# A change to a kernel

A Trainium2 kernel in raw Bass. Each change is traced through the code before it is run; then its result is given, and at the end why.

## The inputs

From the reference program:

~~~python
kernel_name = 'mk_perceiver_d1_seqx_r2_d00bf1'
~~~

The reference program's inputs, by name, type and shape:

~~~text
x: float32 [1, 512, 512]
ctx_1024: float32 [1, 8192, 512]
L0_xattn_Wq: float32 [512, 512]
L0_xattn_bq: float32 [512]
L0_xattn_Wk: float32 [512, 512]
L0_xattn_bk: float32 [512]
L0_xattn_Wv: float32 [512, 512]
L0_xattn_bv: float32 [512]
L0_xattn_Wo: float32 [512, 512]
L0_xattn_bo: float32 [512]
L0_attn_W_Q: float32 [512, 512]
L0_attn_W_K: float32 [512, 512]
L0_attn_W_V: float32 [512, 512]
L0_attn_W_O: float32 [512, 512]
L0_attn_q_ln_w: float32 [32]
L0_attn_q_ln_b: float32 [32]
L0_attn_k_ln_w: float32 [32]
L0_attn_k_ln_b: float32 [32]
L0_attn_sparse_W_V: float32 [16, 32, 128]
L0_attn_sparse_W_O: float32 [16, 128, 32]
L0_ffn_Wg: float32 [512, 8]
L0_ffn_W1: float32 [8, 512, 1024]
L0_ffn_b1: float32 [8, 1024]
L0_ffn_W2: float32 [8, 1024, 512]
L0_ffn_b2: float32 [8, 512]
~~~

## The kernel

This version passes the check below. Parts that the changes do not touch are left out, as marked.

~~~python
from contextlib import ExitStack
import concourse.bass as bass
from concourse import mybir
F32 = mybir.dt.float32
F32R = mybir.dt.float32r
BF16 = mybir.dt.bfloat16
U32 = mybir.dt.uint32
ALU = mybir.AluOpType
ACT = mybir.ActivationFunctionType
AX = mybir.AxisListType
P = 128
D = 512
DC = D // P
N = 512
NT = N // P
# ... lines 16 to 18 left out
KT = CH // P
H = 16
HD = D // H
HG = P // HD
G = H // HG
SCALE = HD ** -0.5
EPS = 1e-5
KEEP = 128
TOPM = 128
E = 8
# ... lines 29 to 31 left out
STK = 3 * HD
SPILL = 7
# ... lines 34 to 36 left out
BLOCKS = NCH // 2
PER_BLOCK = G * NT * 2
ITEMS = ([("k", 0), ("k", 1)]
# ... lines 40 to 42 left out
MROW = STK
class Ctx:
    pass
def f32(ap):
    return ap.bitcast(F32)
def allocators(nc, stack, tag):
    def sb(name, shape, dt=F32):
        return stack.enter_context(nc.sbuf_tensor(f"{tag}_{name}", shape, dt))
    def pb(name, shape, dt=F32):
        return stack.enter_context(nc.psum_tensor(f"{tag}_{name}", shape, dt))
    def sem(name):
        return stack.enter_context(nc.semaphore(f"{tag}_{name}"))
# ... lines 55 to 60 left out
        mm = pe.matmul(out, left, right, start=(n == 0), stop=(n == 3 * len(a) - 1))
# ... lines 62 to 64 left out
    raw = c.raw[i % 2]
# ... lines 66 to 72 left out
    two = slice(2 * w, 2 * w + 2)
# ... lines 74 to 81 left out
        sb, pb, _ = allocators(nc, stack, "prep")
        def sem(name):
            c.spent.append(nc.alloc_semaphore(name=f"prep_{name}"))
            return c.spent[-1]
# ... lines 86 to 88 left out
        std = sb("std", [P, NT])
        rstd = sb("rstd", [P, NT])
        h = sb("h", [P, NT, D])
        hT = sb("hT", [P, DC, N])
        tp = [pb(f"tp{i}", [P, N]) for i in range(2)]
# ... lines 94 to 96 left out
        s_stats, s_var, s_std, s_rstd, s_h = sem("stats"), sem("var"), sem("std"), sem("rstd"), sem("h")
        s_tp, s_hT, s_q, s_qT, s_qhi, s_qlo, s_whi, s_wlo = (
            sem(n) for n in ("tp", "hT", "q", "qT", "qhi", "qlo", "whi", "wlo"))
        block = stack.enter_context(nc.Block())
        @block.sync
        def _(sp):
            def weights(name):
                return c.dram[name].rearrange("(k p) o -> p k o", p=P)
            sp.dma_start(c.x[:, :, :], c.dram["x"].rearrange("(t p) d -> p t d", p=P)).then_inc(x_in, 16)
            sp.dma_start(w_raw["wq"][:, :, :], weights("WqT")).then_inc(wq_in, 16)
            sp.dma_start(c.raw[0][:, :, :], c.dram["ctx"][0]).then_inc(c.ctx_in[0], 16)
            sp.dma_start(w_raw["wk"][:, :, :], weights("WkT")).then_inc(wk_in, 16)
            sp.dma_start(c.raw[1][:, :, :], c.dram["ctx"][1]).then_inc(c.ctx_in[1], 16)
            sp.dma_start(w_raw["wv"][:, :, :], weights("WvT")).then_inc(wv_in, 16)
            for w in range(2):
                store_keys(sp, c, 0, w, 2 * w + 2)
            sp.wait_ge(small_in, 48)
        @block.gpsimd
        def _(pool):
            pool.memset(c.ident[:, :], 0.0).then_inc(s_ident, 1)
            pool.wait_ge(s_ident, 1)
            pool.affine_select(out=c.ident[:, :], in_=c.ident[:, :], compare_op=ALU.not_equal, fill=1.0,
                               base=0, pattern=[[-1, P]], channel_multiplier=1).then_inc(s_ident, 1)
            pool.memset(c.ones[:, :], 1.0).then_inc(s_const, 1)
            pool.wait_ge(s_const, 1)
            split_chunk(pool, c, 0)
            split_chunk(pool, c, 1)
            pool.wait_ge(s_whi, 2)
            pool.tensor_tensor(c.wv_lo[:, :, :], w_raw["wv"][:, :, :], f32(c.wv_hi[:, :, :]), ALU.subtract).then_inc(s_const, 1)
# ... lines 126 to 147 left out
        def _(dve):
            dve.wait_ge(x_in, 16)
            layer_norm(dve, c.x, h, stats, mv, std, rstd, s_stats, s_var, s_std, s_rstd, s_h)
            dve.wait_ge(s_whi, 1)
            dve.tensor_tensor(c.wk_lo[:, :, :], w_raw["wk"][:, :, :], f32(c.wk_hi[:, :, :]), ALU.subtract).then_inc(s_wlo, 1)
            for g in range(G):
                dve.wait_ge(s_qT, g + 1)
                dve.tensor_copy(c.q_hi[:, g, :], h[:, g, :]).then_inc(s_qhi, 1)
                dve.wait_ge(s_qhi, g + 1)
                dve.tensor_tensor(c.q_lo[:, g, :], h[:, g, :], f32(c.q_hi[:, g, :]), ALU.subtract).then_inc(s_qlo, 1)
            for g in range(G):
                dve.wait_ge(c.k_hi_done, g + 1)
                dve.scalar_tensor_tensor(out=c.k_lo[:, g, :], in0=c.proj[g % 2][:, :], scalar=c.bk[:, g:g + 1],
                                         in1=f32(c.k_hi[0][:, g, :]), op0=ALU.add, op1=ALU.subtract).then_inc(c.k_lo_done, 1)
# ... lines 162 to 202 left out
def project_context(nc, c):
# ... lines 204 to 215 left out
        at, end = begun(i), min(begun(i + 1), WHOLE * (len(ITEMS) * KT - FIRST))
# ... lines 217 to 222 left out
    with ExitStack() as stack:
        sb, pb, _ = allocators(nc, stack, "ctx")
        used = []
        def sem(name):
            used.append(nc.alloc_semaphore(name=f"ctx_{name}"))
            return used[-1]
        hi, lo, k_hi, k_lo, proj = c.hi, c.lo, c.k_hi, c.k_lo, c.proj
# ... lines 230 to 233 left out
        best = sb("best", [P, H * NT, BLOCKS])
        dif = pb("dif", [P, 2 * CH])
        tot = [pb(f"tot{i}", [P, 2 * CH]) for i in range(2)]
        s_out, k_hi_done, k_lo_done = c.s_out, c.k_hi_done, c.k_lo_done
        v_done, s_pair, s_dif, s_size, s_tot, s_max, s_best, s_stack = (
            sem(n) for n in ("v_done", "pair", "dif", "size", "tot", "max", "best", "stack"))
# ... lines 240 to 243 left out
        block = stack.enter_context(nc.Block())
# ... lines 245 to 248 left out
        def _(sp):
# ... lines 250 to 259 left out
            for o in range(4 * len(ITEMS)):
# ... lines 261 to 266 left out
                w, two = at // 2, slice(at - 1, at + 1)
# ... lines 268 to 282 left out
        def _(pool):
            def pairs(m):
                pool.wait_ge(k_hi_done, 8 * (m + 1))
                if m >= 2:
                    pool.wait_ge(s_tot, PER_BLOCK * (m - 1))
                even, odd = f32(k_hi[0][:, :, :]), f32(k_hi[1][:, :, :])
                pool.tensor_tensor(k_sum[m % 2][:, :, :], even, odd, ALU.add).then_inc(s_pair, 1)
                pool.tensor_tensor(k_dif[m % 2][:, :, :], even, odd, ALU.subtract).then_inc(s_pair, 1)
            for i in range(2, len(ITEMS)):
                if i % 4 == 2 and i > 2:
                    pairs(i // 4)
                split_chunk(pool, c, i)
        @block.tensor
        def _(pe):
            def project(o, begin, end):
                kind, n = ITEMS[o // 4]
# ... lines 299 to 307 left out
                cols = slice(at * P, at * P + P)
# ... lines 309 to 317 left out
            def scores(i, out, keys, done):
                m, g, t, half = place(i)
                for r in range(2):
                    rows = slice(HD * (2 * half + r), HD * (2 * half + r) + HD)
# ... lines 322 to 345 left out
        def _(act):
            def evacuate(o):
                kind, n = ITEMS[o // 4]
                at, bank = o % 4, proj[o % 2][:, :]
# ... lines 350 to 372 left out
        def _(dve):
            def low(o):
                kind, n = ITEMS[o // 4]
# ... lines 376 to 402 left out
def stack_copies(engine, stacks, part, place, s_copy):
    for j in range(HG):
        src, dst = part[HD * j:HD * j + HD, :, :], stacks[HD * place:HD * place + HD, j::HG, :]
        if engine.engine == mybir.EngineType.SP:
            engine.dma_start(f32(dst), src).then_inc(s_copy, 16)
        elif engine.engine == mybir.EngineType.Activation:
            engine.activation(dst, src, ACT.Copy).then_inc(s_copy, 1)
        else:
            engine.tensor_copy(dst, src).then_inc(s_copy, 1)
def attend_context(nc, c):
    CHUNKS = 3
    PER_G = NCH * KT
    TILES = G * PER_G
    SLOTS = 6
    PAIRS = 3
# ... lines 418 to 426 left out
    with ExitStack() as stack:
        sb, pb, sem = allocators(nc, stack, "att")
        kst = [sb(f"kst{b}", [STK + 2, HG, CH], F32R) for b in range(CHUNKS)]
        val = [sb(f"val{b}", [P, KT, P]) for b in range(CHUNKS)]
        pr = sb("pr", [P, SLOTS, HG, N])
        tot = [sb(f"tot{b}", [P, HG, N]) for b in range(2)]
        rs = sb("rs", [P, N])
        whole = sb("whole", [P, N])
        sc = [pb(f"sc{s}", [P, 2 * N]) for s in range(PAIRS)]
        o, den = pb("o", [P, N]), pb("den", [P, N])
        k_in = [sem(f"k_in{b}") for b in range(CHUNKS)]
        v_in = [sem(f"v_in{b}") for b in range(CHUNKS)]
        s_ones, s_sc, s_exp, s_pv, s_add, s_sum, s_whole = (
            sem(n) for n in ("ones", "sc", "exp", "pv", "add", "sum", "whole"))
        s_rs, s_norm, s_out = sem("rs"), sem("norm"), sem("out")
        s_row = [sem(f"row{half}") for half in range(2)]
        shift_hi = sb("shift_hi", [P, H, NT], F32R)
        stats = sb("stats", [P, NT, 6])
        mv = sb("mv", [P, NT, 2])
        std = sb("std", [P, NT])
        rstd = sb("rstd", [P, NT])
# ... lines 448 to 454 stand in the diff
        s_shift, s_turned = sem("shift"), sem("turned")
        shift = c.yT[:, 0, :].rearrange("p (t w) -> p t w", w=P)
        stage, s_stage = c.yT[:, 1, :], sem("stage")
        parts = shift.rearrange("p t (j w) -> p j t w", w=HD)
        def turn(pe, out):
            for t in range(NT):
                mm = pe.transpose(out[:, t * P:(t + 1) * P], shift[:, t, :], c.ident[:, :])
            mm.then_inc(s_turned, 1)
        def take_row(engine, h, bank, done):
            j = h % HG
            src, dst = bank[HD * j:HD * j + 2, 0:N], c.stacks[MROW:MROW + 2, h, :]
            if engine.engine == mybir.EngineType.Activation:
                engine.activation(dst, src, ACT.Copy).then_inc(done, 1)
            else:
                engine.tensor_copy(dst, src).then_inc(done, 1)
        def weigh(engine, g):
# ... lines 471 to 492 stand in the diff
                pool.memset(f32(kst[b][MROW:MROW + 2, :, :]), 1.0).then_inc(s_ones, 1)
            pool.wait_ge(s_ones, CHUNKS)
            pool.wait_ge(bo_in, 16)
            for t in range(NT):
                pool.tensor_tensor(c.x[:, t, :], c.x[:, t, :], c.yT[:, 2, :], ALU.add).then_inc(s_bo, 1)
            pool.wait_ge(s_bo, NT)
            for g in range(G - 1):
                if g:
                    pool.wait_ge(s_out, g)
                pool.wait_ge(s_stage, g + 1)
                for h in range(HG * (g + 1), HG * (g + 2)):
                    take_row(pool, h, stage, s_row[0])
                    pool.wait_ge(s_row[0], HG // 2 + h - HG + 1)
# ... lines 506 to 513 stand in the diff
                g, chunk, b = m // NCH, m % NCH, m % CHUNKS
                if m >= CHUNKS:
                    sp.wait_ge(s_sc, 2 * KT * (m - CHUNKS + 1))
                for row, part in ((0, 0), (1, 1), (2, 0)):
                    sp.dma_start(f32(kst[b][HD * row:HD * row + HD, :, :]),
                                 c.k_dram[chunk, g, part].rearrange("(j d) k -> d j k", j=HG)).then_inc(k_in[b], 16)
                if m >= CHUNKS:
                    sp.wait_ge(s_pv, KT * (m - CHUNKS + 1))
                sp.dma_start(val[b][:, :, :], c.v_dram[chunk, g]).then_inc(v_in[b], 16)
                if m == NCH // 2:
                    sp.dma_start(c.yT[:, 2, :], c.dram["bo"].broadcast_to([P, D])).then_inc(bo_in, 16)
                    load_affine(sp, c)
                if NCH <= m < NCH + 2 * len(SELF_WEIGHTS) and m % 2:
                    load_self_weight(sp, c, m // 2 - NCH // 2)
                if m == 2 * NCH:
# ... lines 529 to 535 stand in the diff
            pe.wait_ge(s_shift, 4)
            turn(pe, sc[0])
            pe.wait_ge(s_ones, CHUNKS)
            for half in range(2):
                pe.wait_ge(s_row[half], HG // 2)
            def scores(pair):
                T, s = divmod(pair, 2)
# ... lines 543 to 545 left out
                if T % PER_G == 0 and s == 0 and T:
                    pe.wait_ge(s_row[0], HG // 2 + HG * (T // PER_G))
                if pair >= PAIRS:
                    pe.wait_ge(s_exp, pair - PAIRS + 1)
                for r in range(2):
                    j = 2 * s + r
                    mm = pe.matmul(sc[pair % PAIRS][:, r * N:(r + 1) * N], kst[m % CHUNKS][:, j, at:at + P],
# ... lines 553 to 566 left out
            def sums(b):
                last = (starts + [TILES])[b + 1] - 1
# ... lines 569 to 613 left out
        def _(act):
# ... lines 615 to 617 left out
            for T in range(TILES):
# ... lines 619 to 621 left out
                for s in range(2):
                    act.wait_ge(s_sc, 2 * T + s + 1)
                    act.activation(pr[:, T % SLOTS, 2 * s:2 * s + 2, :],
                                   sc[(2 * T + s) % PAIRS][:, :].rearrange("p (j q) -> p j q", j=2), ACT.Exp,
                                   scale=SCALE).then_inc(s_exp, 1)
# ... lines 627 to 638 left out
        def _(dve):
            def shifts(g):
                heads = slice(HG * g, HG * g + HG)
# ... lines 642 to 652 left out
            def add(T):
# ... lines 654 to 715 left out
def add_and_normalise(nc, c, name, srcT, w, w_in, hT, h):
    with ExitStack() as stack:
        sb, pb, sem = allocators(nc, stack, name)
        stats = sb("stats", [P, NT, 6])
        mv = sb("mv", [P, NT, 2])
        std = sb("std", [P, NT])
        rstd = sb("rstd", [P, NT])
        acc = [pb(f"acc{t}", [P, D]) for t in range(NT)]
        tp = pb("tp", [P, DC, N])
        s_mm, s_x, s_stats, s_var, s_std, s_h, s_tp, s_hT = (
            sem(n) for n in ("mm", "x", "stats", "var", "std", "h", "tp", "hT"))
        block = stack.enter_context(nc.Block())
        @block.tensor
        def _(pe):
            pe.wait_ge(w_in, 16)
            for t in range(NT):
                for k in range(DC):
                    mm = pe.matmul(acc[t][:, :], srcT[:, k, t * P:(t + 1) * P], w[:, k, :],
                                   start=(k == 0), stop=(k == DC - 1))
                mm.then_inc(s_mm, 1)
            for t in range(NT):
                pe.wait_ge(s_h, t + 1)
                for k in range(DC):
                    mm = pe.transpose(tp[:, k, t * P:(t + 1) * P], h[:, t, k * P:(k + 1) * P], c.ident[:, :])
            mm.then_inc(s_tp, 1)
# ... lines 741 to 762 left out
        def _(act):
            for t in range(NT):
                act.wait_ge(s_var, t + 1)
                act.activation(std[:, t:t + 1], std[:, t:t + 1], ACT.Sqrt).then_inc(s_std, 1)
            act.wait_ge(s_tp, 1)
            for k in range(DC // 2, DC):
                act.activation(hT[:, k, :], tp[:, k, :], ACT.Copy).then_inc(s_hT, 1)
            act.wait_ge(s_hT, DC // 2)
# ... lines 771 to 774 left out
def add_up(pool, out, src, room, s_add, done):
    half = src.shape[-1] // 2
    pool.tensor_tensor(room[:, :, 0:half], src[:, :, 0:half], src[:, :, half:], ALU.add).then_inc(s_add, 1)
    while half > 1:
        half, done = half // 2, done + 1
        pool.wait_ge(s_add, done)
        dst = room[:, :, 0:half] if half > 1 else out.unsqueeze(2)
        pool.tensor_tensor(dst, room[:, :, 0:half], room[:, :, half:2 * half], ALU.add).then_inc(s_add, 1)
    return done + 1
def load_mixing(sp, c, s_mm):
    wv, wo = mixing_parts(c)
    for j in range(HG):
        sp.dma_start(wv[HD * j:HD * j + HD, :, :], c.dram["spVT"]).then_inc(c.mix_in, 16)
    sp.wait_ge(s_mm, NT)
    for i in range(2):
        part = c.dram["spOT"][:, HD // 2 * i:HD // 2 * i + HD // 2, :]
        for j in range(2 * HG):
            sp.dma_start(wo[i][H * j:H * j + H, :, :], part).then_inc(c.mix_in, 16)
SELF_WEIGHTS = ("sWqT", "sWkT", "sWvT", "sWoT")
def load_self_weight(sp, c, n):
    w, s_in = ((c.swqT, c.sq_in), (c.swkT, c.sk_in), (c.swvT, c.sv_in), (c.swoT, c.so_in))[n]
    sp.dma_start(w[:, :, :], c.dram[SELF_WEIGHTS[n]].rearrange("(k p) o -> p k o", p=P)).then_inc(s_in, 16)
def load_affine(sp, c):
    for j in range(HG):
        sp.dma_start(c.aff[HD * j:HD * j + HD, :], c.dram["affine"]).then_inc(c.aff_in, 16)
def self_projections(nc, c):
# ... lines 801 to 842 stand in the diff
                for k in range(DC):
                    mm = pe.matmul(out[:, :], c.hT[:, k, t * P:(t + 1) * P], w[:, k, :],
                                   start=(k == 0), stop=(k == DC - 1))
                return mm
# ... lines 847 to 859 stand in the diff
                    pe.wait_ge(c.sk_in, 16)
# ... lines 861 to 936 stand in the diff
        s_v, s_val, s_om, s_bv, s_bo = (sem(n) for n in ("v", "val", "om", "bv", "bo"))
        rs = sb("rs", [P, N])
        held = sb("held", [P, 2, N])
        s_take = sem("take")
        full = [pb(f"full{i}", [P, N]) for i in range(2)]
        rows = pb("rows", [P, N])
# ... lines 943 to 983 stand in the diff
                    at = slice(HD * j, HD * j + HD)
                    pe.matmul(o[at, :], c.sval[:, u, P * g + HD * j:P * g + HD * j + HD], pr[:, T % 2, j, :],
                              start=(u == 0), stop=(u == NT - 1))
                for j in range(HG):
# ... lines 988 to 1000 stand in the diff
                if i % NT == NT - 1 and (i + LEAD) // NT <= H:
                    turn((i + LEAD) // NT - 1)
                if i % STEPS == 0:
                    pe.wait_ge(s_row, HG * (i // STEPS + 1))
                scores(i)
                if i % HG == HG - 1 and i >= 2 * HG - 1:
                    weighted(i // HG - 1)
            weighted(G * NT - 1)
        @block.scalar
# ... lines 1010 to 1023 stand in the diff
                    act.wait_ge(s_pv, T - 1)
                act.wait_ge(s_sc, i + 1)
                act.activation(pr[:, T % 2, i % HG, :], sc[i % 3][:, :], ACT.Exp, scale=SCALE).then_inc(s_exp, 1)
                if i % NT == NT - 1 and (i + LEAD) // NT <= H:
                    to_rows((i + LEAD) // NT - 1)
        @block.gpsimd
        def _(pool):
# ... lines 1031 to 1033 left out
            done = add_up(pool, om[:, 0:HD // 2], wo[0], room, s_om, 0)
            pool.wait_ge(s_om, done)
            done = add_up(pool, om[:, HD // 2:], wo[1], room, s_om, done)
            pool.wait_ge(s_om, done)
            done = add_up(pool, vm[:, :], wv, room, s_om, done)
            pool.wait_ge(s_om, done)
            pool.tensor_scalar(om[:, :], om[:, :], 1.0 / TOPM, None, ALU.mult).then_inc(s_om, 1)
            pool.wait_ge(s_om, done + 1)
            pool.wait_ge(s_bv, 1)
            for j in range(HG):
                rows_ = slice(HD * j, HD * j + HD)
                pool.tensor_scalar(c.mix_bv[rows_, H * j:H * j + H], vm[rows_, :], 1.0 / TOPM, None, ALU.mult).then_inc(s_bv, 1)
                pool.wait_ge(s_bv, 2 + j)
            bo = c.mix_bo
            for half in range(2):
                rows_ = slice(64 * half, 64 * half + 64)
                pool.tensor_copy(bo[rows_, :, :], om[rows_, :].unsqueeze(1).broadcast_to([64, HG, HD])).then_inc(s_bo, 1)
                pool.wait_ge(s_bo, 3 * half + 1)
                pool.affine_select(out=bo[rows_, :, :], in_=bo[rows_, :, :], compare_op=ALU.is_ge, fill=0.0, base=0,
                                   pattern=[[-H, HG], [0, HD]], channel_multiplier=1).then_inc(s_bo, 1)
                pool.wait_ge(s_bo, 3 * half + 2)
                pool.affine_select(out=bo[rows_, :, :], in_=bo[rows_, :, :], compare_op=ALU.is_ge, fill=0.0, base=H - 1,
                                   pattern=[[H, HG], [0, HD]], channel_multiplier=-1).then_inc(s_bo, 1)
# ... lines 1057 to 1104 stand in the diff
        blank = sb("blank", [P, D])
        flat = sb("flat", [P, G, N])
        z = sb("z", [P, 2, N])
        left = sb("left", [P, 2, N])
        top = sb("top", [P, 2, 8])
# ... lines 1110 to 1112 left out
        s_zp, s_z, s_zs, s_y, s_yT = (sem(n) for n in ("zp", "z", "zs", "y", "yT"))
        s_top, s_left, s_flat_act, s_flat_dve = sem("top"), sem("left"), sem("flat_act"), sem("flat_dve")
        s_blank, s_wiped = sem("blank"), sem("wiped")
        block = stack.enter_context(nc.Block())
        def regroup(j, i):
            rows_per_block = N // H
            dst = flat[HD * i:HD * i + HD, :, :].rearrange("d b (t g j) -> d b t g j", g=G, j=HG)[:, :, :, :, j]
            src = c.aoT[HD * j:HD * j + HD, :, :].rearrange("d g (b i t) -> d b i t g", i=HG, t=rows_per_block)[:, :, i, :, :]
# ... lines 1121 to 1137 left out
        def _(pool):
            pool.memset(blank[:, :], 0.0).then_inc(s_blank, 1)
# ... lines 1140 to 1165 left out
        def _(pe):
            pe.wait_ge(s_flat_act, HG * HG // 2)
            pe.wait_ge(s_flat_dve, HG * HG // 2)
            for g in range(G):
                mm = pe.matmul(zp[g // 2][64 * (g % 2):64 * (g % 2) + 64, :], c.mix_bv[:, :], flat[:, g, :], start=True, stop=True)
                if g % 2:
                    mm.then_inc(s_zp, 1)
            for g in range(G):
                pe.wait_ge(s_zs, g // 2 + 1)
                rows = slice(64 * (g % 2), 64 * (g % 2) + 64)
                pe.matmul(yp[g][:, :], c.mix_bo[rows, :, :].rearrange("p j d -> p (j d)"), zs[rows, g // 2, :],
                          start=True, stop=True).then_inc(s_y, 1)
        @block.scalar
        def _(act):
            for j in range(HG // 2):
                for i in range(HG):
                    dst, src = regroup(j, i)
                    act.activation(dst, src, ACT.Copy).then_inc(s_flat_act, 1)
        @block.scalar
        def _(act):
            for g in range(G):
                act.wait_ge(s_y, g + 1)
                act.activation(c.yT[:, g, :], yp[g][:, :], ACT.Copy).then_inc(s_yT, 1)
            act.wait_ge(s_yT, G)
def route(nc, c):
    with ExitStack() as stack:
        sb, pb, sem = allocators(nc, stack, "rt")
        iota = sb("iota", [P, E])
        turn = sb("turn", [P, SPILL])
        earlier = sb("earlier", [P, P])
# ... lines 1196 to 1207 left out
        two = sb("two", [P, NT])
# ... lines 1209 to 1213 left out
        place = sb("place", [P, NT, E])
# ... lines 1215 to 1220 left out
        tp = pb("tp", [P, N])
        s_lg, s_step, s_exp, s_set, s_mask, s_rank, s_score, s_tp, s_scT = (
            sem(n) for n in ("lg", "step", "exp", "set", "mask", "rank", "score", "tp", "scT"))
        s_sub, s_slot, s_owner = sem("sub"), sem("slot"), sem("owner")
        block = stack.enter_context(nc.Block())
        @block.gpsimd
        def _(pool):
            pool.iota(iota[:, :], pattern=[[1, E]], base=0, channel_multiplier=0,
                      allow_small_or_imprecise_dtypes=True).then_inc(s_set, 1)
            pool.iota(turn[:, :], pattern=[[1, SPILL]], base=0, channel_multiplier=0,
                      allow_small_or_imprecise_dtypes=True).then_inc(s_set, 1)
            pool.memset(every[:, :], 1.0).then_inc(s_set, 1)
            pool.iota(c.number[:, :], pattern=[[1, P]], base=0, channel_multiplier=0,
                      allow_small_or_imprecise_dtypes=True).then_inc(s_set, 1)
            pool.wait_ge(s_set, 4)
            pool.affine_select(out=earlier[:, :], in_=every[:, :], compare_op=ALU.is_gt, fill=0.0,
                               base=0, pattern=[[1, P]], channel_multiplier=-1).then_inc(s_set, 1)
# ... lines 1238 to 1257 left out
        def _(act):
            act.wait_ge(s_sub, 1)
            act.activation(ex[:, :, :], ex[:, :, :], ACT.Exp).then_inc(s_exp, 1)
            act.wait_ge(s_tp, 1)
            act.activation(c.scT[:, :], tp[0:E, :], ACT.Copy).then_inc(s_scT, 1)
            act.wait_ge(s_scT, 1)
        @block.vector
        def _(dve):
# ... lines 1266 to 1271 left out
            def wide(ap, n=E):
                return ap.unsqueeze(2).broadcast_to([P, NT, n])
# ... lines 1274 to 1328 left out
    TILES = E + SPILL
    KEPT = TILES - 2
    with ExitStack() as stack:
        sb, pb, sem = allocators(nc, stack, "ex")
        w1, w2 = c.w1, c.w2
        room = f32(c.stacks[:, :, :])
# ... lines 1335 to 1347 left out
        bias = [yp[0][:, :], yp[1][:, :], *halves]
        last = [*halves, tx[:, :, :].rearrange("p k q -> p (k q)"), spare[:, :]]
        s_own, s_bias, s_plus, s_step, s_part, s_turn, s_back, s_last, s_full = (
            sem(n) for n in ("own", "bias", "plus", "step", "part", "turn", "back", "last", "full"))
# ... lines 1352 to 1356 left out
        block = stack.enter_context(nc.Block())
        @block.sync
        def _(sp):
            def rows(tau):
                if tau >= XIN:
                    sp.wait_ge(s_tx, tau - XIN + 1)
                sp.dma_start(xin[tau % XIN], c.rows_dram[tau * P:tau * P + P, :]).then_inc(x_in[tau % XIN], 16)
# ... lines 1364 to 1560 left out
def perceiver_layer(nc, dram):
# ... lines 1562 to 1567 left out
    with ExitStack() as whole:
        sb, pb, sem = allocators(nc, whole, "g")
        c.ident = sb("ident", [P, P])
        c.ones = sb("ones", [P, HD])
        c.x = sb("x", [P, NT, D])
        c.hT = sb("hT", [P, DC, N])
        c.bq, c.bk, c.bv = sb("bq", [P, DC]), sb("bk", [P, DC]), sb("bv", [P, DC])
        c.neg = sb("neg", [P, H, NT])
        c.stacks = sb("stacks", [P, H, N], F32R)
# ... lines 1577 to 1592 left out
                sem(n) for n in ("hi", "lo", "out", "k_hi_done", "k_lo_done"))
            prepare(nc, c)
            project_context(nc, c)
        with ExitStack() as own:
            sb, pb, sem = allocators(nc, own, "o")
            c.swoT = sb("swoT", [P, DC, D])
            c.aoT = sb("aoT", [P, G, N])
            c.yT = sb("yT", [P, G, N])
            c.mix_bv, c.mix_bo = sb("mix_bv", [P, HG * H]), sb("mix_bo", [P, HG, HD])
            c.mix_in = sem("mix_in")
            c.wo_in, c.sq_in, c.sk_in, c.sv_in, c.so_in, c.aff_in = (
                sem(n) for n in ("wo_in", "sq_in", "sk_in", "sv_in", "so_in", "aff_in"))
            with ExitStack() as attention:
                sb, pb, sem = allocators(nc, attention, "a")
                c.swqT, c.swkT, c.swvT = (sb(n, [P, DC, D]) for n in ("swqT", "swkT", "swvT"))
                c.aff = sb("aff", [P, 4])
                c.woT = sb("woT", [P, DC, D])
# ... lines 1610 to 1615 stand in the diff
                sb, pb, sem = allocators(nc, ffn, "m")
                c.w1 = [sb(f"w1_{b}", [P, DC, FF]) for b in range(AHEAD)]
                c.w2 = [sb(f"w2_{b}", [P, FC, D]) for b in range(AHEAD)]
                c.in1 = [sem(f"in1_{b}") for b in range(AHEAD)]
                c.in2 = [sem(f"in2_{b}") for b in range(AHEAD)]
                c.wg = sb("wg", [P, DC, E])
                c.b1 = sb("b1", [P, FC, E])
                c.b2 = sb("b2", [E, D])
                c.gate_in = sem("gate_in")
                sparse_mix(nc, c)
                c.h = sb("h", [P, NT, D])
                add_and_normalise(nc, c, "so", c.yT, c.swoT, c.so_in, c.hT, h=c.h)
# ... lines 1628 to 1633 left out
                c.s_spread = sem("spread")
                route(nc, c)
                experts(nc, c)
def kernel(**inputs):
# ... lines 1638 to 1660 left out
    dram = {n: nc.dram_tensor(f"in_{n}", v.shape, _mybir.dt.from_np(v.dtype), kind="ExternalInput").ap()
            for n, v in arrays.items()}
    dram["out"] = nc.dram_tensor("out_0", (N, D), F32, kind="ExternalOutput").ap()
# ... lines 1664 to 1666 left out
~~~

## The check

Each version is built for the chip and then run in the instruction-level simulator with its race detector on. The run must end, and the outputs must be finite and agree with the reference within bounds. A version can fail by a data race, a semaphore race, a deadlock, NaN or inf, wrong values, a read of memory that it has not written, or a refusal by the build. The simulator fills memory that was never written with NaN and refuses most reads of bytes that still belong to an earlier tile. The race detector takes semaphore waits and drains, with what follows from them, as order. Queue order serves between TensorE's matmuls and transposes, except in the row-tile case below; on another engine it does not order a compute instruction's write after an earlier compute instruction's read, whatever the distance. It also counts as data races, when nothing orders them, two engines on one PSUM bank and 32-partition quadrant, reads included; two matmuls from different row tiles of one tiling mode into one bank and quadrant; and two Pool instructions in which different Q7 cores both read or both write the same 16 partitions, the cores being counted from each operand's start partition. A wait on an engine's compute instruction covers its earlier compute instructions. Most reads of SBUF or PSUM bytes last written under another tensor's name are refused, padding included.

## Change 1, to the kernel above

~~~diff
--- before.py
+++ after.py
@@ -448,7 +448,7 @@
         xh = pr[:, (TILES - 2) % SLOTS - 2, :, :]
         banks = [sc[(2 * TILES - n) % PAIRS][:, half * N:(half + 1) * N] for n in (3, 2, 1) for half in range(2)]
         acc, tp = banks[0:NT], banks[NT:] + [o[:, :], den[:, :]]
-        s_bo, bo_in, s_mean = sem("bo"), sem("bo_in"), sem("mean")
+        s_bo, bo_in = sem("bo"), sem("bo_in")
         s_mm, s_x, s_stats, s_rstd, s_var, s_std, s_h, s_tp, s_hT = (
             sem(n) for n in ("mm", "x", "stats", "rstd", "var", "std", "h", "tp", "hT"))
         block = stack.enter_context(nc.Block())
@@ -471,22 +471,6 @@
             engine.tensor_tensor(c.aoT[:, g, :], whole[:, :], rs[:, :], ALU.mult).then_inc(s_norm, 1)
             engine.wait_ge(s_norm, g + 1)
             engine.tensor_scalar(c.aoT[:, g, :], c.aoT[:, g, :], c.bv[:, g:g + 1], None, ALU.add).then_inc(s_out, 1)
-        def centre(pool, n):
-            w = (c.swqT, c.swkT)[n][:, :, :].rearrange("p k (h d) -> p k h d", d=HD)
-            pool.wait_ge((c.sq_in, c.sk_in)[n], 16)
-            pool.wait_ge(s_out, n + 2)
-            done = 7 * DC * n
-            for k in range(DC):
-                room = c.yT[:, 3, 0:D // 2].rearrange("p (h d) -> p h d", h=H)
-                mean = c.yT[:, 3, D // 2:D // 2 + H]
-                done = add_up(pool, mean, w[:, k, :, :], room, s_mean, done)
-                pool.wait_ge(s_mean, done)
-                pool.tensor_scalar(mean, mean, 1.0 / HD, None, ALU.mult).then_inc(s_mean, 1)
-                pool.wait_ge(s_mean, done + 1)
-                pool.tensor_tensor(w[:, k, :, :], w[:, k, :, :], mean.unsqueeze(2).broadcast_to([P, H, HD]),
-                                   ALU.subtract).then_inc(s_mean, 1)
-                done += 2
-                pool.wait_ge(s_mean, done)
         @block.gpsimd
         def _(pool):
             for b in range(CHUNKS):
@@ -506,8 +490,6 @@
                 pool.wait_ge(s_rs, g + 1)
                 pool.wait_ge(s_whole, g + 1)
                 weigh(pool, g)
-                if g:
-                    centre(pool, g - 1)
         @block.sync
         def _(sp):
             for m in range(G * NCH):
@@ -529,7 +511,6 @@
                     sp.dma_start(c.woT[:, :, :], c.dram["WoT"].rearrange("(k p) o -> p k o", p=P)).then_inc(c.wo_in, 16)
             sp.wait_ge(s_row[0], HG // 2 + HG * (G - 1))
             sp.wait_ge(s_bo, NT)
-            sp.wait_ge(s_mean, 2 * 7 * DC)
             load_mixing(sp, c, s_mm)
         @block.tensor
         def _(pe):
@@ -801,42 +782,33 @@
     TILES = 2 * NT
     with ExitStack() as stack:
         sb, pb, sem = allocators(nc, stack, "sp")
-        spread = sb("spread", [P, TILES, H])
-        std = sb("std", [P, TILES, H])
-        rstd = sb("rstd", [P, TILES, H])
-        sq = sb("sq", [P, 2, D])
-        nrm = sb("nrm", [P, 2, D])
+        total = sb("total", [P, TILES, H])
+        mean = sb("mean", [P, 2, H])
+        spread = sb("spread", [P, 2, H])
+        std = sb("std", [P, 2, H])
+        rstd = sb("rstd", [P, 2, H])
+        cen = sb("cen", [P, 3, D])
+        sq = sb("sq", [P, D])
         full = sb("full", [P, 2, G, P])
-        hi = [sb(f"hi{n}", [P, G, N], F32R) for n in range(2)]
-        lo = [sb(f"lo{n}", [P, G, N], F32R) for n in range(2)]
+        hi, lo = c.own_hi, c.own_lo
         raw = [pb(f"raw{n}", [P, D]) for n in range(TILES)]
-        s_raw, s_sq, s_spread, s_var, s_std, s_rstd, s_nrm, s_tp, s_full, s_hi, s_lo, s_v, s_val, s_ones = (
-            sem(n) for n in ("raw", "sq", "spread", "var", "std", "rstd", "nrm", "tp", "full", "hi", "lo", "v", "val", "ones"))
-        s_copy_dve, s_copy_dma = sem("copy_dve"), sem("copy_dma")
+        s_raw, s_total, s_mean, s_cen, s_sq, s_spread, s_var, s_std, s_rstd, s_nrm, s_tp, s_full, s_hi, s_lo, s_v, s_ones = (
+            sem(n) for n in ("raw", "total", "mean", "cen", "sq", "spread", "var", "std", "rstd", "nrm", "tp", "full", "hi",
+                             "lo", "v", "ones"))
+        s_last, s_val = sem("last"), sem("val")
         nc.clear_and_free_semaphores(c.spent)
         block = stack.enter_context(nc.Block())
-        HALF = N // 2
-        STACKS = ((c.stacks, (0, 1), 2), (c.skst, (0, 2), 1))
         def heads(ap):
             return ap.rearrange("p (h d) -> p h d", d=HD)
         def wide(ap):
             return ap.unsqueeze(2).broadcast_to([P, H, HD])
-        def rows(n, place, j, cols):
-            return STACKS[n][0][HD * place:HD * place + HD, j::HG, cols]
         @block.sync
         def _(sp):
-            def copies(n, part, place, cols):
-                for j in range(HG):
-                    sp.dma_start(f32(rows(n, place, j, cols)), f32(part[HD * j:HD * j + HD, :, cols])).then_inc(s_copy_dma, 16)
-            for n, cols, done in ((0, slice(0, N), NT), (1, slice(0, HALF), NT + NT // 2), (1, slice(HALF, N), TILES)):
-                _, places, place = STACKS[n]
-                sp.wait_ge(s_hi, done)
-                for at in places:
-                    if not (n and at == 0 and done == TILES):
-                        copies(n, hi[n], at, cols)
-                sp.wait_ge(s_lo, done)
-                copies(n, lo[n], place, cols)
-            sp.wait_ge(s_copy_dma, 16 * HG * 8)
+            sp.wait_ge(s_hi, NT)
+            for place in (0, 1):
+                stack_copies(sp, c.stacks, f32(hi[0][:, :, :]), place, c.s_copy)
+            sp.wait_ge(s_lo, NT)
+            stack_copies(sp, c.stacks, f32(lo[0]), 2, c.s_copy)
         @block.tensor
         def _(pe):
             def project(out, w, t):
@@ -847,13 +819,8 @@
             def turn(n):
                 pe.wait_ge(s_nrm, n + 1)
                 for g in range(G):
-                    mm = pe.transpose(raw[n][:, g * P:(g + 1) * P], nrm[:, n % 2, g * P:(g + 1) * P], c.ident[:, :])
+                    mm = pe.transpose(raw[n][:, g * P:(g + 1) * P], cen[:, n % 3, g * P:(g + 1) * P], c.ident[:, :])
                 mm.then_inc(s_tp, 1)
-            def values(t):
-                if t == 0:
-                    pe.wait_ge(c.sv_in, 16)
-                pe.wait_ge(s_full, t + 1)
-                project(raw[t], c.swvT, t).then_inc(s_v, 1)
             pe.wait_ge(c.sq_in, 16)
             for n in range(TILES):
                 if n == NT:
@@ -861,76 +828,103 @@
                 project(raw[n], c.swkT if n >= NT else c.swqT, n % NT).then_inc(s_raw, 1)
                 if n >= 2:
                     turn(n - 2)
+            pe.wait_ge(c.sv_in, 16)
+            pe.wait_ge(s_hi, 1)
+            pe.wait_ge(s_full, 1)
+            project(raw[0], c.swvT, 0).then_inc(s_v, 1)
             turn(TILES - 2)
-            values(0)
             turn(TILES - 1)
-            values(1)
         @block.vector
         def _(dve):
-            def split(n):
-                kind, t = divmod(n, NT)
-                at = slice(t * P, t * P + P)
-                dve.wait_ge(s_full, n + 1)
-                dve.tensor_copy(hi[kind][:, :, at], full[:, n % 2, :, :]).then_inc(s_hi, 1)
-                dve.wait_ge(s_hi, n + 1)
-                dve.tensor_tensor(lo[kind][:, :, at], full[:, n % 2, :, :], f32(hi[kind][:, :, at]), ALU.subtract).then_inc(s_lo, 1)
-            for n in range(TILES):
+            def spreads(n):
                 dve.wait_ge(s_sq, n + 1)
-                dve.tensor_reduce(spread[:, n, :], heads(sq[:, n % 2, :]), AX.X, ALU.add).then_inc(s_spread, 1)
+                dve.tensor_reduce(spread[:, n % 2, :], heads(sq[:, :]), AX.X, ALU.add).then_inc(s_spread, 1)
                 dve.wait_ge(s_spread, n + 1)
-                dve.tensor_scalar(std[:, n, :], spread[:, n, :], 1.0 / HD, EPS, ALU.mult, ALU.add).then_inc(s_var, 1)
-                if 3 <= n < TILES - 1:
-                    split(n - 3)
+                if n >= 2:
+                    dve.wait_ge(s_rstd, n - 1)
+                dve.tensor_scalar(std[:, n % 2, :], spread[:, n % 2, :], 1.0 / HD, EPS, ALU.mult, ALU.add).then_inc(s_var, 1)
+            def centre(n):
+                dve.wait_ge(s_raw, n + 1)
+                dve.tensor_reduce(total[:, n, :], heads(raw[n][:, :]), AX.X, ALU.add).then_inc(s_total, 1)
+                dve.wait_ge(s_total, n + 1)
+                dve.tensor_scalar(mean[:, n % 2, :], total[:, n, :], 1.0 / HD, None, ALU.mult).then_inc(s_mean, 1)
+                if n >= 3:
+                    dve.wait_ge(s_tp, n - 2)
+                dve.wait_ge(s_mean, n + 1)
+                dve.tensor_tensor(heads(cen[:, n % 3, :]), heads(raw[n][:, :]), wide(mean[:, n % 2, :]),
+                                  ALU.subtract).then_inc(s_cen, 1)
+            def scale(n):
                 dve.wait_ge(s_std, n + 1)
-                dve.reciprocal(rstd[:, n, :], std[:, n, :]).then_inc(s_rstd, 1)
-                if n >= 2:
-                    dve.wait_ge(s_tp, n - 1)
+                dve.reciprocal(rstd[:, n % 2, :], std[:, n % 2, :]).then_inc(s_rstd, 1)
                 dve.wait_ge(s_rstd, n + 1)
-                dve.tensor_tensor(heads(nrm[:, n % 2, :]), heads(raw[n][:, :]), wide(rstd[:, n, :]), ALU.mult).then_inc(s_nrm, 1)
-            for n in range(TILES - 4, TILES):
-                split(n)
-            for j in range(HG):
-                dve.tensor_copy(rows(1, 0, j, slice(HALF, N)), f32(hi[1][HD * j:HD * j + HD, :, HALF:])).then_inc(s_copy_dve, 1)
-            dve.wait_ge(s_copy_dve, HG)
+                dve.tensor_tensor(heads(cen[:, n % 3, :]), heads(cen[:, n % 3, :]), wide(rstd[:, n % 2, :]),
+                                  ALU.mult).then_inc(s_nrm, 1)
+            centre(0)
+            for n in range(1, TILES):
+                spreads(n - 1)
+                centre(n)
+                scale(n - 1)
+            spreads(TILES - 1)
+            scale(TILES - 1)
+            n = TILES - 1
+            dve.wait_ge(s_full, n + 1)
+            dve.wait_ge(s_hi, n + 1)
+            dve.tensor_tensor(lo[1][:, :, N - P:], full[:, n % 2, :, :], f32(hi[1][:, :, N - P:]), ALU.subtract).then_inc(s_last, 1)
+            dve.wait_ge(s_last, 1)
         @block.scalar
         def _(act):
+            def root(n):
+                act.wait_ge(s_var, n + 1)
+                act.activation(std[:, n % 2, :], std[:, n % 2, :], ACT.Sqrt).then_inc(s_std, 1)
+            def square(n):
+                if n >= 1:
+                    act.wait_ge(s_spread, n)
+                act.wait_ge(s_cen, n + 1)
+                act.activation(sq[:, :], cen[:, n % 3, :], ACT.Square).then_inc(s_sq, 1)
             def affine(n):
-                col = 2 * (n // NT)
+                kind, t = divmod(n, NT)
+                col = 2 * kind
                 act.wait_ge(s_tp, n + 1)
+                src = raw[n][:, :].rearrange("p (g q) -> p g q", g=G)
+                act.activation(hi[kind][:, :, t * P:t * P + P], src, ACT.Identity,
+                               scale=c.aff[:, col:col + 1], bias=c.aff[:, col + 1:col + 2]).then_inc(s_hi, 1)
                 if n >= 2:
                     act.wait_ge(s_lo, n - 1)
-                act.activation(full[:, n % 2, :, :], raw[n][:, :].rearrange("p (g q) -> p g q", g=G), ACT.Identity,
+                act.activation(full[:, n % 2, :, :], src, ACT.Identity,
                                scale=c.aff[:, col:col + 1], bias=c.aff[:, col + 1:col + 2]).then_inc(s_full, 1)
-            def values(t):
-                act.wait_ge(s_v, t + 1)
-                act.activation(c.sval[:, t, :], raw[t][:, :], ACT.Copy).then_inc(s_val, 1)
             act.wait_ge(c.aff_in, 16 * HG)
             for n in range(TILES):
-                act.wait_ge(s_raw, n + 1)
+                if n:
+                    root(n - 1)
+                square(n)
                 if n >= 2:
-                    act.wait_ge(s_spread, n - 1)
-                act.activation(sq[:, n % 2, :], raw[n][:, :], ACT.Square).then_inc(s_sq, 1)
-                if n >= 3:
-                    affine(n - 3)
-                act.wait_ge(s_var, n + 1)
-                act.activation(std[:, n, :], std[:, n, :], ACT.Sqrt).then_inc(s_std, 1)
-            for n in range(TILES - 3, TILES):
-                affine(n)
-            for t in range(NT // 2):
-                values(t)
-            act.wait_ge(s_val, NT // 2)
+                    affine(n - 2)
+            root(TILES - 1)
+            affine(TILES - 2)
+            act.wait_ge(s_v, 1)
+            act.activation(c.sval[:, 0, :], raw[0][:, :], ACT.Copy).then_inc(s_val, 1)
+            affine(TILES - 1)
+            act.wait_ge(s_hi, TILES)
+            act.wait_ge(s_val, 1)
         @block.gpsimd
         def _(pool):
             pool.memset(f32(c.skst[MROW:MROW + 2, :, :]), 1.0).then_inc(s_ones, 1)
             pool.wait_ge(s_ones, 1)
+            for n in range(TILES - 1):
+                kind, t = divmod(n, NT)
+                at = slice(t * P, t * P + P)
+                pool.wait_ge(s_hi, n + 1)
+                pool.wait_ge(s_full, n + 1)
+                pool.tensor_tensor(lo[kind][:, :, at], full[:, n % 2, :, :], f32(hi[kind][:, :, at]), ALU.subtract).then_inc(s_lo, 1)
+                pool.wait_ge(s_lo, n + 1)
 def self_attend(nc, c):
     STEPS = HG * NT
     LEAD = STEPS + NT
     with ExitStack() as stack:
         sb, pb, sem = allocators(nc, stack, "sa")
-        shift = sb("shift", [P, MROW + 2 * H * NT])
-        shift_hi = sb("shift_hi", [P, H * NT], F32R)
-        pr = sb("pr", [P, 2, HG, N])
+        shift = sb("shift", [P, MROW + H * NT])
+        pr = c.own_pr
+        hi, lo = c.own_hi, c.own_lo
         room = sb("room", [P, H, TOPM // 2])
         vm = sb("vm", [P, H])
         om = sb("om", [P, HD])
@@ -943,41 +937,50 @@
         sc = [pb(f"sc{i}", [P, N]) for i in range(3)]
         o = pb("o", [P, N])
         den = pb("den", [P, N])
-        s_full, s_max, s_set, s_hi, s_parts, s_t, s_row, s_sc, s_exp, s_pv, s_rs, s_out = (
-            sem(n) for n in ("full", "max", "set", "hi", "parts", "t", "row", "sc", "exp", "pv", "rs", "out"))
+        s_full, s_max, s_set, s_parts, s_t, s_row, s_sc, s_exp, s_pv, s_rs, s_out = (
+            sem(n) for n in ("full", "max", "set", "parts", "t", "row", "sc", "exp", "pv", "rs", "out"))
         block = stack.enter_context(nc.Block())
+        PIECES = 4
+        COLS = N // PIECES
+        @block.sync
+        def _(sp):
+            for place in (0, 2):
+                stack_copies(sp, c.skst, f32(hi[1][:, :, :]), place, c.s_copy)
+            stack_copies(sp, c.skst, f32(lo[1]), 1, c.s_copy)
+            sp.wait_ge(c.s_copy, 16 * 2 * 3 * HG)
         @block.tensor
         def _(pe):
-            def values(t, bank):
-                for k in range(DC):
-                    mm = pe.matmul(bank[:, :], c.hT[:, k, t * P:(t + 1) * P], c.swvT[:, k, :],
-                                   start=(k == 0), stop=(k == DC - 1))
-                mm.then_inc(s_v, 1)
+            def value_product(n):
+                t, k = 1 + n // DC, n % DC
+                mm = pe.matmul(sc[t - 1][:, :], c.hT[:, k, t * P:(t + 1) * P], c.swvT[:, k, :],
+                               start=(k == 0), stop=(k == DC - 1))
+                if k == DC - 1:
+                    mm.then_inc(s_v, 1)
             def whole(i):
                 if i >= 2:
                     pe.wait_ge(s_max, i - 1)
                 h, t = divmod(i, NT)
-                pe.matmul(full[i % 2][:, :], c.stacks[0:STK, h, t * P:(t + 1) * P], c.skst[0:STK, h, :],
+                g, j = divmod(h, HG)
+                at = slice(HD * j, HD * j + HD)
+                pe.matmul(full[i % 2][:, :], hi[0][at, g, t * P:(t + 1) * P], hi[1][at, g, :],
                           start=True, stop=True).then_inc(s_full, 1)
             def turn(h):
-                pe.wait_ge(s_parts, 2 * h + 2)
+                pe.wait_ge(s_parts, h + 1)
                 if h >= 1:
                     pe.wait_ge(s_row, h)
                 for t in range(NT):
                     i = h * NT + t
-                    mm = pe.transpose(rows[0:MROW + 2, t * P:(t + 1) * P], shift[:, 2 * i:2 * i + MROW + 2], c.ident[:, :])
+                    mm = pe.transpose(rows[0:MROW + 1, t * P:(t + 1) * P], shift[:, i:i + MROW + 1], c.ident[:, :])
                 mm.then_inc(s_t, 1)
             def scores(i):
                 g, u, j = i // STEPS, i // HG % NT, i % HG
                 if i >= 3:
                     pe.wait_ge(s_exp, i - 2)
-                pe.matmul(sc[i % 3][:, :], c.skst[:, HG * g + j, u * P:(u + 1) * P],
-                          c.stacks[0:STK + 2, HG * g + j, :], start=True, stop=True).then_inc(s_sc, 1)
+                pe.matmul(sc[i % 3][:, :], c.skst[0:STK + 1, HG * g + j, u * P:(u + 1) * P],
+                          c.stacks[0:STK + 1, HG * g + j, :], start=True, stop=True).then_inc(s_sc, 1)
             def weighted(T):
                 g, u = divmod(T, NT)
                 pe.wait_ge(s_exp, HG * T + HG)
-                if T == 0:
-                    pe.wait_ge(s_val, NT // 2)
                 if u == 0 and g >= 1:
                     pe.wait_ge(s_take, 2 * g)
                 for j in range(HG):
@@ -988,13 +991,16 @@
                     at = slice(HD * j, HD * j + HD)
                     mm = pe.matmul(den[at, :], c.ones[:, :], pr[:, T % 2, j, :], start=(u == 0), stop=(u == NT - 1))
                 mm.then_inc(s_pv, 1)
-            pe.wait_ge(s_set, 1)
             for i in range(LEAD):
                 whole(i)
+                if i == 0:
+                    pe.wait_ge(s_set, 1)
                 if i % NT == NT - 1 and i > NT:
                     turn(i // NT - 1)
-                if i in (HG, 2 * HG):
-                    values(NT // 2 + i // HG - 1, (o, den)[i // HG - 1])
+                if 1 <= i <= DC * (NT - 1):
+                    value_product(i - 1)
+            pe.wait_ge(s_val, NT - 1)
+            pe.wait_ge(c.s_copy, 16 * 2 * 3 * HG)
             for i in range(STEPS * G):
                 if i + LEAD < STEPS * G:
                     whole(i + LEAD)
@@ -1010,14 +1016,14 @@
         def _(act):
             def to_rows(h):
                 act.wait_ge(s_t, h + 1)
-                act.activation(c.stacks[MROW:MROW + 2, h, :], rows[MROW:MROW + 2, :], ACT.Copy).then_inc(s_row, 1)
-            def values(n, bank):
-                act.wait_ge(s_v, n + 1)
-                act.activation(c.sval[:, NT // 2 + n, :], bank[:, :], ACT.Copy).then_inc(s_val, 1)
+                act.activation(c.stacks[MROW:MROW + 1, h, :], rows[MROW:MROW + 1, :], ACT.Copy).then_inc(s_row, 1)
+            def values(t):
+                act.wait_ge(s_v, t)
+                act.activation(c.sval[:, t, :], sc[t - 1][:, :], ACT.Copy).then_inc(s_val, 1)
             for h in range(HG):
+                if h:
+                    values(h)
                 to_rows(h)
-                if h < NT // 2:
-                    values(h, (o, den)[h])
             for i in range(STEPS * G):
                 T = i // HG
                 if i % HG == 0 and T >= 2:
@@ -1057,48 +1063,46 @@
                 pool.wait_ge(s_bo, 3 * half + 3)
         @block.vector
         def _(dve):
-            parts = shift[:, MROW:].rearrange("p (i two) -> p i two", two=2)
             dve.memset(shift[:, 0:MROW], 0.0).then_inc(s_set, 1)
-            def normalise(g):
-                if g == 0:
-                    dve.wait_ge(s_om, 7)
+            def normalise(g, piece):
+                at = slice(COLS * piece, COLS * piece + COLS)
                 if g < G - 1:
-                    total, values = held[:, 0, :], held[:, 1, :]
+                    total, values = held[:, 0, at], held[:, 1, at]
                     dve.wait_ge(s_take, 2 * g + 2)
                 else:
-                    total, values = den[:, :], o[:, :]
+                    total, values = den[:, at], o[:, at]
                     dve.wait_ge(s_pv, NT * G)
+                if g == 0 and piece == 0:
+                    dve.wait_ge(s_om, 7)
                 if g >= 1:
-                    dve.wait_ge(s_out, g)
-                dve.reciprocal(rs[:, :], total).then_inc(s_rs, 1)
-                dve.wait_ge(s_rs, g + 1)
-                dve.tensor_tensor(c.aoT[:, g, :], values, rs[:, :], ALU.mult).then_inc(s_out, 1)
+                    dve.wait_ge(s_out, PIECES * (g - 1) + piece + 1)
+                dve.reciprocal(rs[:, at], total).then_inc(s_rs, 1)
+                dve.wait_ge(s_rs, PIECES * g + piece + 1)
+                dve.tensor_tensor(c.aoT[:, g, at], values, rs[:, at], ALU.mult).then_inc(s_out, 1)
             def take(g):
                 dve.wait_ge(s_pv, NT * (g + 1))
                 if g >= 1:
-                    dve.wait_ge(s_out, g)
+                    dve.wait_ge(s_out, PIECES * g)
                 for n, bank in enumerate((den, o)):
                     dve.tensor_copy(held[:, n, :], bank[:, :]).then_inc(s_take, 1)
+            later = [(g, piece) for g in range(G) for piece in range(PIECES)]
             for h in range(H):
                 for i in range(NT * h, NT * h + NT):
                     dve.wait_ge(s_full, i + 1)
                     dve.tensor_reduce(c.neg[:, h, i % NT:i % NT + 1], full[i % 2][:, :], AX.X, ALU.max).then_inc(s_max, 1)
                     if i % STEPS == HG * 2 and i // STEPS >= 2:
                         take(i // STEPS - 2)
-                at = slice(NT * h, NT * h + NT)
-                best = c.neg[:, h, :]
+                at = slice(MROW + NT * h, MROW + NT * h + NT)
                 dve.wait_ge(s_max, NT * (h + 1))
-                dve.tensor_scalar(shift_hi[:, at], best, -1.0, None, ALU.mult).then_inc(s_hi, 1)
-                dve.wait_ge(s_hi, h + 1)
-                dve.tensor_copy(parts[:, at, 0], f32(shift_hi[:, at])).then_inc(s_parts, 1)
-                dve.scalar_tensor_tensor(out=parts[:, at, 1], in0=best, scalar=-1.0, in1=f32(shift_hi[:, at]),
-                                         op0=ALU.mult, op1=ALU.subtract).then_inc(s_parts, 1)
-                if h % HG == 3 and h // HG >= 2:
-                    normalise(h // HG - 2)
+                dve.tensor_scalar(shift[:, at], c.neg[:, h, :], -1.0, None, ALU.mult).then_inc(s_parts, 1)
+                if h >= 2 * HG + 2:
+                    normalise(*later.pop(0))
+            while later[0][0] < G - 2:
+                normalise(*later.pop(0))
             take(G - 2)
-            for g in (G - 2, G - 1):
-                normalise(g)
-            dve.wait_ge(s_out, G)
+            for g, piece in later:
+                normalise(g, piece)
+            dve.wait_ge(s_out, PIECES * G)
 def sparse_mix(nc, c):
     with ExitStack() as stack:
         sb, pb, sem = allocators(nc, stack, "mix")
@@ -1610,6 +1614,10 @@
                 attend_context(nc, c)
                 c.skst = sb("skst", [STK + 2, H, N], F32R)
                 c.sval = sb("sval", [P, NT, D])
+                c.own_hi = [sb(f"own_hi{n}", [P, G, N], F32R) for n in range(2)]
+                c.own_pr = sb("own_pr", [P, 2, HG, N])
+                c.own_lo = [c.own_pr[:, n, :, :] for n in range(2)]
+                c.s_copy = sem("copy")
                 self_projections(nc, c)
                 self_attend(nc, c)
             with ExitStack() as ffn:
~~~

### Trace

1. Hunks in order.
- attend_context: `s_mean`, `centre`, its call and SP's `s_mean` wait removed; swqT and swkT stay raw.
- self_projections buffers: `total`, `mean`, `cen` [P,3,D], one `sq`, two-slot spread/std/rstd; hi/lo become `c.own_hi`, `c.own_lo`; new semaphores total, mean, cen, last.
- SP: 12 DMAs into c.stacks on `c.s_copy`, no closing wait.
- PE: turn reads `cen`; only V tile 0 is projected, into raw[0].
- DVE: centre/spreads/scale; last lo piece on `s_last`.
- ACT: root/square/affine; ACT writes hi. Pool writes lo for n=0..6.
- self_attend: `pr = c.own_pr`; one shift row; SP copies to c.skst; value_product into sc[0..2]; `whole` reads hi directly; scores over STK+1 rows; normalise in 4 pieces.
- perceiver_layer: own_hi, own_pr, own_lo (views of own_pr), s_copy.

2. Removed centring. The waits on sq_in/sk_in go, but PE keeps `pe.wait_ge(c.sq_in, 16)` and the sk_in wait. Centring the projection per head equals projecting with centred weights, so the value is unchanged. Pool's dropped `s_out` waits guarded only yT[:,3].

3. self_projections, DVE against ACT and PE (TILES=8). centre(n) waits s_raw n+1, reads raw[n], writes cen[n%3] after s_tp≥n-2 (turn(n-3) done); square(n-3) is covered by the earlier s_sq wait in spreads(n-3). mean[n%2]: last read by the subtract of centre(n-2); the s_total n+1 wait is on a later DVE instruction and covers it. spread[n%2]: read by the tensor_scalar of spreads(n-2), covered by s_rstd n-1 in scale(n-2). std slot: s_rstd≥n-1. rstd[n%2]: read by the mult of scale(n-2); at n=2 the s_mean≥4 wait in centre(3) follows it; at n=7 s_spread≥8 follows scale(6). sq: `act.wait_ge(s_spread, n)`. scale overwrites cen after s_std n+1, root(n) comes after square(n) on ACT. Ordered throughout.

4. Deadlock here? centre(3) needs turn(0): PE issues it after project(2), needs s_nrm 1 from scale(0), which needs root(0), which needs spreads(0), which needs square(0). All earlier. affine(n) needs s_lo n-1 from Pool, which needs s_hi and s_full n-1 from affine(n-2). affine(7) needs s_lo 6; Pool reaches 7. V into raw[0] waits s_hi 1, s_full 1 and comes before turn(6); affine(0) needs only turn(0). No cycle. turn(n) overwrites raw[n] after s_nrm n+1, so after centre's reads.

5. s_copy. Projections: 3 places × 4 × 16 = 192; attend: 192 more; both waits ask 16·2·3·4 = 384, the full count, so no partial meeting. The first 12 DMAs stay in flight past the block end; they read hi[0] and lo[0] and write stacks rows 0:96. to_rows writes row 96 (MROW=96) only. pr writes (exp) follow s_sc, which follows PE's 384 wait, so own_pr is overwritten after lo is read. own_lo and pr share the name own_pr. A DMA of `f32(dst)` from f32 views is no cast.

6. Shift and rows. shift is [P,160]; turn(h) reads columns i:i+97; for i=63 that is 63:160, in bounds. For h=0, t=3 columns 3:100: memset 0:96 (s_set) and parts 96:100 (s_parts 1). Later parts are written at higher columns. Column i+96 becomes row 96. Matches `at`. One rounded shift per query cancels in the softmax; the max from hi only is close. skst row 96 is ones from Pool's memset.

7. value_product: i=1..12 gives n=0..11, t=1..3 into sc[0..2]; ACT values(h) waits s_v h; PE waits s_val 3 before scores. turn(0) at i=7 follows value_product n=3 at i=4; values(3) precedes to_rows(3), turn(3) at i=19 needs s_row 3. No cycle.

8. normalise order. Pieces pop at h=10..15: (0,0..3) at h=10..13, (1,0),(1,1) at h=14,15. take(0) at i=40 (h=10) precedes (0,0). take(1) at i=56 (h=14, i=56) waits s_out 4, given at h=13; (1,0) follows at the end of h=14. take(2) waits s_out 8 after (1,2),(1,3). s_rs counts 4g+piece+1 match. take(1) waits s_pv 8: weighted(7) is issued at main i=35, PE wholes up to i+20=55 by then need s_max 54, already given. Fine. The reciprocal's rs[at] slot is guarded by s_out 4(g-1)+piece+1.

9. The new `whole`. lhsT is `hi[0][at, g, ...]` and rhs `hi[1][at, g, :]`, with `at = HD*j : HD*j+32`. Contraction K=32 starting at partition 0, 32, 64 or 96, so each head j is a different row tile; the Trainium skill, "TensorE: Matmul & The Clock Gate", says the row position follows the operands' start partition, 96 included. Output is full[i%2], all 128 partitions. Same bank, different row tile: whole(i) and whole(i-2), e.g. i=4 (j=1) and i=2 (j=0) into full[0]. `pe.wait_ge(s_max, i - 1)` at i=4 asks 3: reduce i=2 done, which waited s_full 3, whole(2) done. Ordered. whole(0) and (1) write banks fresh to this block. The other banks (rows, sc, o, den) are written by K=128 or K=97 matmuls in other modes and other banks. The row-tile rule is met.

10. Legality of operands. Both `whole` operands are F32R. ACT writes F32R hi from PSUM; ACT already writes F32R c.stacks in to_rows, and the dtype is 4 bytes. Pool's subtract has two SBUF inputs at partition 0 and an F32 output. scores use K=97 rows of F32R; the Trainium skill does not say that an odd row count is refused. centre's subtract has one PSUM input. Transpose in_ [128,97] to rows[0:97], fp32.

11. PSUM: 8 raw banks; self_attend 2+1+3+1+1 = 8. ACT and DVE on raw[n]: affine waits s_tp n+1, after DVE's last read. ACT's sval copy of raw[0] waits s_v 1.

12. SBUF in self_projections, KiB per partition. Global: ident 0.5, x 8, hT 8, stacks 32, small ≈0.5: 49, plus unseen lines 1577-1592. own: 8+8+8+0.75 = 24.75. attention: 24+8 = 32, skst 32, sval 8, own_hi 16, own_pr 16: 104. Local: total 0.5, cen 6, sq 2, full 4, small 0.5: 13. Sum ≈191. Before, the locals held hi/lo 32 and ≈13.5. self_attend: 177.75 + shift 0.6, room 4, rs 2, held 4, small ≈0.2 ≈189; growth is own_hi 16, still under the projections' total and under ≈208.

13. Block boundary. Each engine closes on a wait (s_last, s_hi 8, s_val 1, s_lo 7); hi[1], lo[1] reads in self_attend rest on the block end, whose lines are not printed. self_attend's new buffers reuse the projections' local bytes, none of which the in-flight DMAs touch.

14. No fault found on the printed lines. Riskiest new access: the row-tiled `whole` into full[i%2], closed by `pe.wait_ge(s_max, i - 1)`; next, the DMAs in flight across blocks, closed by the 384 waits. Residual risk lies in F32R operand rules and precision of the single shift row. A pass is expected.

Verdict before the run: it passes the check (chance of passing: 70 in 100).

### Result

The version passed the check. It also gave the right result on a Trainium2 chip.

## Why change 1 passed

A near version failed with a data race:

~~~text
PsumBankConflict: PSUM bank conflict (core 0): DVE READ(sp_raw7) and the earlier Activation READ(sp_raw7) both use PSUM bank 7, partitions 0-31, and nothing orders them: the earlier instruction is Activation instruction #952 and engine DVE is only synchronized with Activation instructions through #948.
Prior Instruction I-12636 : ACT Activation wait:S[sp_tp]>=8 out=[dt.float32r@a_own_hi1_set+384:[[2048, 128], [512, 4], [1, 128]]] in=[dt.float32@sp_raw7_set:[[512, 128], [1, 512]], dt.float32@a_aff_set+3:[[4, 128], [1, 1]], dt.float32@a_aff_set+2:[[4, 128], [1, 1]], 0] func=ActivationFunctionType.Identity  update:S[sp_hi]++1
[cut]
~~~

From that version to this one:

~~~diff
--- before.py
+++ after.py
@@ -868,12 +868,8 @@
             scale(TILES - 1)
             n = TILES - 1
-            dve.wait_ge(s_tp, n + 1)
-            dve.wait_ge(s_lo, n - 1)
-            dve.tensor_scalar(full[:, n % 2, :, :], raw[n][:, :].rearrange("p (g q) -> p g q", g=G), c.aff[:, 2:3], c.aff[:, 3:4],
-                              ALU.mult, ALU.add).then_inc(s_last, 1)
-            dve.wait_ge(s_last, 1)
+            dve.wait_ge(s_full, n + 1)
             dve.wait_ge(s_hi, n + 1)
             dve.tensor_tensor(lo[1][:, :, N - P:], full[:, n % 2, :, :], f32(hi[1][:, :, N - P:]), ALU.subtract).then_inc(s_last, 1)
-            dve.wait_ge(s_last, 2)
+            dve.wait_ge(s_last, 1)
         @block.scalar
         def _(act):
@@ -893,9 +889,8 @@
                 act.activation(hi[kind][:, :, t * P:t * P + P], src, ACT.Identity,
                                scale=c.aff[:, col:col + 1], bias=c.aff[:, col + 1:col + 2]).then_inc(s_hi, 1)
-                if n < TILES - 1:
-                    if n >= 2:
-                        act.wait_ge(s_lo, n - 1)
-                    act.activation(full[:, n % 2, :, :], src, ACT.Identity,
-                                   scale=c.aff[:, col:col + 1], bias=c.aff[:, col + 1:col + 2]).then_inc(s_full, 1)
+                if n >= 2:
+                    act.wait_ge(s_lo, n - 1)
+                act.activation(full[:, n % 2, :, :], src, ACT.Identity,
+                               scale=c.aff[:, col:col + 1], bias=c.aff[:, col + 1:col + 2]).then_inc(s_full, 1)
             act.wait_ge(c.aff_in, 16 * HG)
             for n in range(TILES):
~~~

The tightest place is the PSUM tiles `raw[n]`, which both ACT and DVE read. The Trainium skill, "PSUM — Partial Sum Buffer", states that two engines on one bank and quadrant collide, reads against reads included, and that colliding readers mostly get wrong data. The message applies the same rule.

In this version DVE reads `raw[n]` only in `centre(n)`. `turn(n)` waits `pe.wait_ge(s_nrm, n + 1)` on the later `scale(n)`, and `affine(n)` waits `act.wait_ge(s_tp, n + 1)`. Both ACT reads therefore follow DVE's. For n = 7, DVE waits `dve.wait_ge(s_full, n + 1)` and `dve.wait_ge(s_hi, n + 1)`, then reads only SBUF.

The near version skipped ACT's `full` write for the last tile (`if n < TILES - 1`) and built it on DVE with a `tensor_scalar` from `raw[7]`. Its waits were `s_tp` 8, which also releases ACT, and `s_lo` 6, on Pool. The `s_hi` 8 wait came only after the read. The message names the ACT side: I-12636, waiting `sp_tp>=8`, writing `a_own_hi1` at +384 from `sp_raw7`. The DVE side is cut; it is likely that `tensor_scalar`, the only DVE read of `raw[7]` after the transpose. The near version on a chip: not run.

The trace in hindsight. Two statements are false: step 2's on the `s_out` waits, and step 13's "Each engine closes on a wait", since SP ends on its DMA starts and PE on `turn(TILES - 1)`, with no closing wait. Step 11 decided it ("affine waits s_tp n+1, after DVE's last read"), though in one line, while the last step ranked the row-tiled `whole` as riskiest. Step 2's "guarded only yT[:,3]" is wrong: `s_out` n+2 waited on Pool's own `weigh`, which does not touch `yT`; the dropped `s_mean` wait before `load_mixing` went unchecked. Step 10 closed on an absent rule, step 12 on a sum without left-out lines, step 13 on the unprinted block end and allocator reuse. The pass and the chip run settle the F32R operands, the 97-row contraction, the space and the precision of the single shift row, for these inputs.

To carry over. When a change moves a PSUM evacuation between ACT and DVE, list every reader of that bank and check that, of two on different engines, one is ordered after the other's completion, by its own wait or through another engine's waits, as `affine(n)` is here through `turn(n)`; a common wait on the matmul's semaphore alone releases both at once, and two engines' reads of one bank and quadrant that nothing orders are a conflict.
